# A change to a kernel

A Trainium2 kernel in Tile. Each change is traced through the code before it is run; then its result is given, and at the end why.

## The reference

~~~python
import numpy as np
import jax
import jax.numpy as jnp
def _softmax(x, axis=-1):
    return jax.nn.softmax(x, axis=axis)
def _gelu(x):
    return jax.nn.gelu(x, approximate=True)
def _silu(x):
    return jax.nn.silu(x)
def _sigmoid(x):
    return jax.nn.sigmoid(x)
def _layernorm(x, axis=-1, eps=1e-5):
    m = jnp.mean(x, axis=axis, keepdims=True)
    v = jnp.var(x, axis=axis, keepdims=True)
    return (x - m) / jnp.sqrt(v + eps)
def _scatter_add(tgt, idx, src, axis=0):
    return tgt.at[idx].add(src)
def _segment_sum(src, seg, n):
    return jax.ops.segment_sum(src, seg, n)
kernel_name = 'mk_conv_preact_d2_conv_nhwc768_6fa7ff'
def setup_inputs(seed: int = 0):
    np.random.seed(seed)
    _w = jnp.asarray
    def _rec_inputs():
        import jax
        import jax.numpy as jnp
        _gk = jax.random.key(seed)
        x = -0.0005963 + 1.001 * jax.random.normal(jax.random.fold_in(_gk, 1), (4, 32, 32, 768), jnp.float32)
        return x
    x = _rec_inputs()
    def _L0_conv_setup():
        import jax, jax.numpy as jnp
        import numpy as np
        NUM_HEADS = 12
        def _get_rel_pos(size: int, rel_pos: jnp.ndarray) -> jnp.ndarray:
            coords = jnp.arange(size)[:, None] - jnp.arange(size)[None, :] + (size - 1)
            return rel_pos[coords]
        key = jax.random.key(seed)
        ks = jax.random.split(key, 6)
        C = 768
        hd = C // NUM_HEADS
        H = W = 32
        x = jax.random.normal(ks[0], (4, H, W, C), dtype=jnp.float32)
        Wqkv = jax.random.normal(ks[1], (C, 3 * C), dtype=jnp.float32) * 0.02
        Wproj = jax.random.normal(ks[2], (C, C), dtype=jnp.float32) * 0.02
        bproj = jax.random.normal(ks[3], (C,), dtype=jnp.float32) * 0.02
        rel_pos_h = jax.random.normal(ks[4], (2 * H - 1, hd), dtype=jnp.float32) * 0.02
        rel_pos_w = jax.random.normal(ks[5], (2 * W - 1, hd), dtype=jnp.float32) * 0.02
        return {'x': x, 'Wqkv': Wqkv, 'Wproj': Wproj, 'bproj': bproj, 'rel_pos_h': rel_pos_h, 'rel_pos_w': rel_pos_w}
    _L0_conv_all = _L0_conv_setup()
    _L0_conv_in = {k: v for k, v in _L0_conv_all.items() if k in ('Wqkv', 'Wproj', 'bproj', 'rel_pos_h', 'rel_pos_w', )}
    del _L0_conv_all
    def _L1_conv_setup():
        import jax, jax.numpy as jnp
        import numpy as np
        NUM_HEADS = 12
        def _rel_index(size):
            return jnp.arange(size)[:, None] - jnp.arange(size)[None, :] + (size - 1)
        key = jax.random.key(seed)
        ks = jax.random.split(key, 7)
        B, H, W, C = (192, 14, 14, 768)
        d = C // NUM_HEADS
        L = 2 * 14 - 1
        return {'x': jax.random.normal(ks[0], (B, H, W, C), dtype=jnp.float32), 'qkv_w': jax.random.normal(ks[1], (3 * C, C), dtype=jnp.float32) * 0.02, 'qkv_b': jax.random.normal(ks[2], (3 * C,), dtype=jnp.float32) * 0.02, 'proj_w': jax.random.normal(ks[3], (C, C), dtype=jnp.float32) * 0.02, 'proj_b': jax.random.normal(ks[4], (C,), dtype=jnp.float32) * 0.02, 'rel_pos_h': jax.random.normal(ks[5], (L, d), dtype=jnp.float32) * 0.02, 'rel_pos_w': jax.random.normal(ks[6], (L, d), dtype=jnp.float32) * 0.02}
    _L1_conv_all = _L1_conv_setup()
    _L1_conv_in = {k: v for k, v in _L1_conv_all.items() if k in ('qkv_w', 'qkv_b', 'proj_w', 'proj_b', 'rel_pos_h', 'rel_pos_w', )}
    del _L1_conv_all
    return {
        "x": x,
        "L0_conv_Wqkv": _L0_conv_in["Wqkv"],
        "L0_conv_Wproj": _L0_conv_in["Wproj"],
        "L0_conv_bproj": _L0_conv_in["bproj"],
        "L0_conv_rel_pos_h": _L0_conv_in["rel_pos_h"],
        "L0_conv_rel_pos_w": _L0_conv_in["rel_pos_w"],
        "L1_conv_qkv_w": _L1_conv_in["qkv_w"],
        "L1_conv_qkv_b": _L1_conv_in["qkv_b"],
        "L1_conv_proj_w": _L1_conv_in["proj_w"],
        "L1_conv_proj_b": _L1_conv_in["proj_b"],
        "L1_conv_rel_pos_h": _L1_conv_in["rel_pos_h"],
        "L1_conv_rel_pos_w": _L1_conv_in["rel_pos_w"],
    }
def reference(x, L0_conv_Wqkv, L0_conv_Wproj, L0_conv_bproj, L0_conv_rel_pos_h, L0_conv_rel_pos_w, L1_conv_qkv_w, L1_conv_qkv_b, L1_conv_proj_w, L1_conv_proj_b, L1_conv_rel_pos_h, L1_conv_rel_pos_w):
    import jax
    import jax.numpy as jnp
    def _L0_conv_ref(x, Wqkv, Wproj, bproj, rel_pos_h, rel_pos_w):
        import jax, jax.numpy as jnp
        import numpy as np
        NUM_HEADS = 12
        def _get_rel_pos(size: int, rel_pos: jnp.ndarray) -> jnp.ndarray:
            coords = jnp.arange(size)[:, None] - jnp.arange(size)[None, :] + (size - 1)
            return rel_pos[coords]
        B, H, W, C = x.shape
        hn = NUM_HEADS
        hd = C // hn
        scale = hd ** (-0.5)
        S = H * W
        qkv = x @ Wqkv
        qkv = qkv.reshape(B, S, 3, hn, hd)
        qkv = jnp.transpose(qkv, (2, 0, 3, 1, 4)).reshape(3, B * hn, S, hd)
        q, k, v = (qkv[0], qkv[1], qkv[2])
        Rh = _get_rel_pos(H, rel_pos_h)
        Rw = _get_rel_pos(W, rel_pos_w)
        r_q = q.reshape(B * hn, H, W, hd)
        rel_h = jnp.einsum('bhwc,hkc->bhwk', r_q, Rh)
        rel_w = jnp.einsum('bhwc,wkc->bhwk', r_q, Rw)
        bias = rel_h[..., :, None] + rel_w[..., None, :]
        bias = bias.reshape(B * hn, S, S)
        scores = scale * jnp.einsum('bqc,bkc->bqk', q, k) + bias
        attn = jax.nn.softmax(scores, axis=-1)
        out = jnp.einsum('bqk,bkc->bqc', attn, v)
        out = out.reshape(B, hn, H, W, hd)
        out = jnp.transpose(out, (0, 2, 3, 1, 4)).reshape(B, H, W, C)
        return out @ Wproj + bproj
    def _L1_conv_ref(x, qkv_w, qkv_b, proj_w, proj_b, rel_pos_h, rel_pos_w):
        import jax, jax.numpy as jnp
        import numpy as np
        NUM_HEADS = 12
        def _rel_index(size):
            return jnp.arange(size)[:, None] - jnp.arange(size)[None, :] + (size - 1)
        B, H, W, C = x.shape
        d = rel_pos_h.shape[1]
        nh = C // d
        N = H * W
        scale = jnp.asarray(d, jnp.float32) ** (-0.5)
        qkv = x.reshape(B, N, C) @ qkv_w.T + qkv_b
        qkv = qkv.reshape(B, N, 3, nh, d).transpose(2, 0, 3, 1, 4).reshape(3, B * nh, N, d)
        q, k, v = (qkv[0], qkv[1], qkv[2])
        q = q * scale
        attn = jnp.einsum('bnd,bmd->bnm', q * scale, k)
        Rh = rel_pos_h[_rel_index(H)]
        Rw = rel_pos_w[_rel_index(W)]
        r_q = q.reshape(B * nh, H, W, d)
        rel_h = jnp.einsum('bhwc,hkc->bhwk', r_q, Rh)
        rel_w = jnp.einsum('bhwc,wkc->bhwk', r_q, Rw)
        attn = (attn.reshape(B * nh, H, W, H, W) + rel_h[:, :, :, :, None] + rel_w[:, :, :, None, :]).reshape(B * nh, N, N)
        attn = jax.nn.softmax(attn, axis=-1)
        out = jnp.einsum('bnm,bmd->bnd', attn, v)
        out = out.reshape(B, nh, H, W, d).transpose(0, 2, 3, 1, 4).reshape(B, H, W, C)
        out = out @ proj_w.T + proj_b
        return out
    def _gn(v, G=32, eps=1e-5):
        B_, H_, W_, C_ = v.shape
        g = v.reshape(B_, H_, W_, G, C_ // G)
        m = jnp.mean(g, axis=(1, 2, 4), keepdims=True)
        s = jnp.var(g, axis=(1, 2, 4), keepdims=True)
        return ((g - m) / jnp.sqrt(s + eps)).reshape(v.shape)
    def _ln_c(v, eps=1e-6):
        m = jnp.mean(v, axis=-1, keepdims=True)
        s = jnp.var(v, axis=-1, keepdims=True)
        return (v - m) / jnp.sqrt(s + eps)
    def _ln_t(v, eps=1e-5):
        m = jnp.mean(v, axis=-1, keepdims=True)
        s = jnp.var(v, axis=-1, keepdims=True)
        return (v - m) / jnp.sqrt(s + eps)
    def _to_tokens(v):
        B_, H_, W_, C_ = v.shape
        return v.reshape(B_, H_ * W_, C_)
    def _from_tokens(t, like):
        return t.reshape(like.shape)
    x = x + _L0_conv_ref(_gn(x), L0_conv_Wqkv, L0_conv_Wproj, L0_conv_bproj, L0_conv_rel_pos_h, L0_conv_rel_pos_w)
    x = x + _L1_conv_ref(_gn(x), L1_conv_qkv_w, L1_conv_qkv_b, L1_conv_proj_w, L1_conv_proj_b, L1_conv_rel_pos_h, L1_conv_rel_pos_w)
    return x
~~~

## The kernel

This version passes the check below.

~~~python
from contextlib import ExitStack
import concourse.bass as bass
import concourse.tile as tile
from concourse import mybir
from concourse._compat import with_exitstack
FP = mybir.dt.float32
AF = mybir.ActivationFunctionType
ALU = mybir.AluOpType
ENGINES = {getattr(mybir.EngineType, e) for e in ("PE", "DVE", "Activation", "Pool", "SP")}
P = 128
B, HW, C = 4, 32, 768
S = HW * HW
NH, D = 12, 64
NC = C // P
NT = S // P
NG, GS = 32, C // 32
EPS = 1e-5
SCALE = D ** -0.5
HALF = 512
LAYERS = 2
NP = NH // 2
FULL = 2 * HW - 1
BIG = 3.0e38
NX, NY = 2 * NC, NC + NC // 2
TOP, LOW = slice(0, D), slice(D, P)
@with_exitstack
def attention_blocks(ctx: ExitStack, tc: tile.TileContext, a: dict, out: bass.AP):
    nc = tc.nc
    PSUM = bass.MemoryType.PSUM
    const = ctx.enter_context(tc.tile_pool(name="const", bufs=1))
    wpool = ctx.enter_context(tc.tile_pool(name="weights", bufs=1))
    wopool = ctx.enter_context(tc.tile_pool(name="wo", bufs=2))
    xpool = ctx.enter_context(tc.tile_pool(name="x", bufs=1))
    apool = ctx.enter_context(tc.tile_pool(name="attn", bufs=11))
    qkpool = ctx.enter_context(tc.tile_pool(name="qk", bufs=2))
    vpool = ctx.enter_context(tc.tile_pool(name="v", bufs=3))
    scpool = ctx.enter_context(tc.tile_pool(name="sc", bufs=6))
    tbpool = ctx.enter_context(tc.tile_pool(name="tb", bufs=3))
    ptpool = ctx.enter_context(tc.tile_pool(name="pt", bufs=2))
    relpool = ctx.enter_context(tc.tile_pool(name="rel", bufs=3))
    iopool = ctx.enter_context(tc.tile_pool(name="io", bufs=4))
    small = ctx.enter_context(tc.tile_pool(name="small", bufs=4))
    dram = ctx.enter_context(tc.tile_pool(name="scratch", bufs=1, space=bass.MemoryType.DRAM))
    dram2 = ctx.enter_context(tc.tile_pool(name="scratch2", bufs=2, space=bass.MemoryType.DRAM))
    ps_s = ctx.enter_context(tc.tile_pool(name="ps_s", bufs=2, space=PSUM))
    ps_m = ctx.enter_context(tc.tile_pool(name="ps_m", bufs=2, space=PSUM))
    mid = [dram.tile([C, S], FP, tag=f"mid{b}", name=f"mid{b}") for b in range(B)]
    srcs = [[a["x"][b] for b in range(B)], mid]
    dsts = [mid, [out[b] for b in range(B)]]
    images = [(l, b) for l in range(LAYERS) for b in range(B)]
    NI = len(images)
    NPAIR = NI * NP
    w_of, wo_of = {}, {}
    tiles = [xpool.tile([P, HALF], FP, tag=f"x{k}", name=f"x{k}") for k in range(NX + NY)]
    x_of, y_of = {0: tiles[:NX]}, {0: tiles[NX:]}
    def make_room(im):
        x, y = x_of[im - 1], y_of[im - 1]
        x_of[im] = spare(im - 1) + y[:3]
        y_of[im] = y[3:NC] + x[NC:]
    def spare(im):
        return y_of[im][NC:] + x_of[im][:NC]
    def load_x(im, c, i, to=None):
        l, b = images[im]
        to = x_of[im][i * NC + c] if to is None else to
        nc.sync.dma_start(
            out=to, in_=srcs[l][b][c * P : (c + 1) * P, i * HALF : (i + 1) * HALF]
        )
    def load_w(g, which):
        im, pair = divmod(g, NP)
        if which == 2:
            w = wpool.tile([P, NC, 2 * P], FP, tag="wv", name=f"wv_{g}")
            src = a[f"wv{images[im][0]}"][pair // 2]
        else:
            w = wpool.tile([P, NC, P], FP, tag=f"w{which}", name=f"w_{g}_{which}")
            src = a[f"wqk{images[im][0]}"][pair, which]
        w_of[g, which] = w
        nc.sync.dma_start(out=w, in_=src.rearrange("p (c o) -> p c o", c=NC))
    for c in range(NC):
        for i in range(2):
            load_x(0, c, i)
    for which in range(3):
        load_w(0, which)
    tabs = {}
    def load_table(l):
        tabs[l] = const.tile([P, 2, 2 * HW], FP, tag="tab", name=f"tab{l}")
        nc.gpsimd.memset(tabs[l], 0.0)
        for i, ax in enumerate("hw"):
            src = a[f"rel{ax}{l}"]
            nc.sync.dma_start(out=tabs[l][:, i, FULL - src.shape[1] : FULL], in_=src)
    def scale_table(l):
        tab = tabs[l]
        for i, ax in enumerate("hw"):
            n = a[f"rel{ax}{l}"].shape[1]
            if n < FULL:
                nc.gpsimd.tensor_copy(
                    tab[:, i, : FULL - n],
                    tab[:, i, FULL - n : FULL - n + 1].to_broadcast([P, FULL - n]),
                )
        nc.gpsimd.tensor_scalar(tab, tab, 1.0 / SCALE, None, ALU.mult)
        tabs[l] = tab.rearrange("p a r -> p (a r)")
    load_table(0)
    scale_table(0)
    bo = []
    for l in range(LAYERS):
        t = const.tile([P, NC], FP, tag=f"bo{l}", name=f"bo{l}")
        nc.sync.dma_start(out=t, in_=a[f"bo{l}"])
        bo.append(t)
    bqkv = const.tile([P, 3, NP], FP, tag="bqkv", name="bqkv")
    nc.sync.dma_start(out=bqkv, in_=a["bqkv1"].rearrange("p (k n) -> p k n", k=3))
    mv_of = {
        im: const.tile([P, NC, 2], FP, tag=f"mv{im}", name=f"mv_{im}") for im in range(NI)
    }
    half_stats = {}
    def stats(im, c, i, x):
        if i == 0:
            half_stats[im] = small.tile([P, 2, 6], FP, tag="st", name=f"st_{im}_{c}")
        st = half_stats[im]
        nc.vector.bn_stats(st[:, i, :], x)
        if i == 1:
            nc.vector.bn_aggr(mv_of[im][:, c, :], st.rearrange("p i s -> p (i s)"))
    def norm(im):
        per = dram2.tile([C, 2], FP, tag="per", name=f"per_{im}")
        back = dram2.tile([C, 2], FP, tag="back", name=f"back_{im}")
        g = small.tile([NG, 2, GS, 2], FP, tag="g", bufs=1, name=f"g_{im}")
        st = small.tile([NG, 2, 6], FP, tag="gst", bufs=1, name=f"gst_{im}")
        mv = small.tile([NG, 3, 2], FP, tag="gmv", bufs=1, name=f"gmv_{im}")
        nrm = small.tile([P, NC, 2], FP, tag="nrm", bufs=2, name=f"nrm_{im}")
        queue = nc.sync if im else nc.scalar
        def gather():
            queue.dma_start(out=per.rearrange("(c p) s -> p c s", p=P), in_=mv_of[im])
        def by_group():
            queue.dma_start(out=g[:, 0, :, :], in_=per.rearrange("(g k) s -> g k s", k=GS))
        def groups():
            for k in range(2):
                nc.vector.bn_stats(st[:, k, :], g[:, 0, :, k])
                nc.vector.bn_aggr(mv[:, k, :], st[:, k, :])
            nc.vector.tensor_scalar(mv[:, 2, 0:1], mv[:, 0, 1:2], mv[:, 1, 0:1], EPS, ALU.add, ALU.add)
            nc.scalar.activation(mv[:, 2, 1:2], mv[:, 2, 0:1], AF.Sqrt)
        def inverses():
            nc.vector.reciprocal(mv[:, 2, 0:1], mv[:, 2, 1:2])
            for k, x in enumerate((mv[:, 0, 0:1], mv[:, 2, 0:1])):
                nc.vector.tensor_copy(g[:, 1, :, k], x.to_broadcast([NG, GS]))
            queue.dma_start(out=back.rearrange("(g k) s -> g k s", k=GS), in_=g[:, 1, :, :])
        def spread():
            queue.dma_start(out=nrm, in_=back.rearrange("(c p) s -> p c s", p=P))
        def apply(c, i):
            x = x_of[im][i * NC + c]
            nc.vector.tensor_scalar(
                x, x, nrm[:, c, 0:1], nrm[:, c, 1:2], ALU.subtract, ALU.mult
            )
        return {1: gather, 2: by_group, 4: groups, 5: inverses, 7: spread}, apply
    qk_of, v_of, rel_of, t_of = {}, {}, {}, {}
    def plain(g):
        return g % NP == 0 or g == 1
    def add(to, t, x, bias=None):
        if bias is None:
            nc.vector.tensor_tensor(to, t, x, ALU.add)
        else:
            nc.vector.scalar_tensor_tensor(to, t, bias, x, ALU.add, ALU.add)
    def project_in(g, unit):
        im, pair = divmod(g, NP)
        xs, ys = x_of[im], y_of[im]
        if unit == 0:
            for which in range(2):
                tag = "qk"[which]
                qk_of[g, which] = qkpool.tile([P, S], FP, tag=tag, name=f"{tag}_{g}")
        if plain(g):
            which, i = divmod(unit, 2)
            w, x = w_of[g, which], xs[i * NC : (i + 1) * NC]
        else:
            w, x = (
                (w_of[g, 0], xs[:NC]), (w_of[g, 4], ys[NC:]),
                (w_of[g, 3], xs[NC:]), (w_of[g, 1], ys[:NC]),
            )[unit]
        t = ps_m.tile([P, 2, HALF], FP, tag="m", name=f"pj_{g}_{unit}")
        for c in range(len(x)):
            for a in range(2):
                rows = slice(a * D, (a + 1) * D)
                nc.tensor.matmul(
                    t[:, a, :], lhsT=w[rows, c, :], rhs=x[c][rows, :],
                    start=(c == 0), stop=(c == len(x) - 1),
                )
            if c < len(x) - 1:
                yield True
        q = [
            qk_of[g, 0][:, i * HALF : (i + 1) * HALF].rearrange("p (m a) -> p m a", a=4)
            for i in range(2)
        ]
        k = qk_of[g, 1].rearrange("p (a m) -> p a m", a=4)
        k = [k[:, :, i * P : (i + 1) * P] for i in range(2)]
        u = [t[:, a, :].rearrange("p (m a) -> p m a", a=4) for a in range(2)]
        t = [x.rearrange("p m a -> p a m") for x in u]
        bias = [None, None]
        if images[im][0]:
            bias = [bqkv[:, which, pair : pair + 1] for which in range(2)]
        if plain(g):
            to = k[i]
            if which == 0:
                to, t = q[i], u
            if images[im][0] == 0:
                nc.scalar.copy(to, t[0])
            else:
                nc.scalar.activation(to, t[0], AF.Identity, bias=bias[which])
            add(to, t[1], to)
        elif unit == 0:
            nc.scalar.copy(k[0], t[0])
            add(q[0], u[1], k[0].rearrange("p a m -> p m a"), bias[0])
        elif unit == 1:
            add(k[0], t[0], k[0])
            add(k[0], t[1], k[0])
        elif unit == 2:
            add(k[1], t[0], k[0])
            add(q[1], u[1], k[1].rearrange("p a m -> p m a"), bias[0])
        else:
            add(k[1], t[0], k[1], bias[1])
            add(k[0], t[0], k[0], bias[1])
            nc.vector.tensor_tensor(k[0], k[0], t[1], ALU.subtract)
        if unit in ((0, 1) if plain(g) else (0, 2)):
            (later if g else mid).append(lambda: positions(g, 1 if unit else 0))
        if g + 1 < NPAIR:
            if unit == (1 if plain(g) else 0):
                later.append(lambda: load_w(g + 1, 0))
            if unit == 3:
                early.append(lambda: load_w(g + 1, 1))
        yield True
    def sum_weights(g):
        w = w_of[g, 0], w_of[g, 1]
        w3 = w_of[g, 3] = wpool.tile([P, NC, P], FP, tag="w3", name=f"w_{g}_3")
        w4 = w_of[g, 4] = wpool.tile([P, NC // 2, P], FP, tag="w4", name=f"w_{g}_4")
        def first():
            nc.scalar.copy(w3[TOP], w[1][LOW])
        def second():
            nc.gpsimd.tensor_tensor(w3[TOP], w3[TOP], w[1][TOP], ALU.add)
            nc.gpsimd.tensor_tensor(w3[LOW], w3[TOP], w[0][TOP], ALU.subtract)
            nc.scalar.copy(w4[TOP], w3[LOW, :3])
            nc.scalar.copy(w4[LOW], w3[LOW, 3:])
            nc.gpsimd.tensor_tensor(w3[LOW], w[0][LOW], w3[LOW], ALU.subtract)
            nc.gpsimd.tensor_tensor(w[1][TOP], w[0][TOP], w[1][TOP], ALU.subtract)
        return first, second
    def sum_input(im, n):
        xs, ys = x_of[im], y_of[im]
        def of(c):
            return (xs[c], xs[NC + c], ys[c], ys[NC + c % 3]) if 0 <= c < NC else 4 * [None]
        a, b, y, z = of(n)
        if a is not None:
            nc.scalar.copy(y[LOW], b[TOP])
        a, b, y, z = of(n - 1)
        if a is not None:
            nc.gpsimd.tensor_tensor(y[TOP], b[LOW], y[LOW], ALU.subtract)
        a, b, y, z = of(n - 2)
        if a is not None:
            half = TOP if n - 2 < 3 else LOW
            nc.vector.tensor_tensor(z[half], y[TOP], a[TOP], ALU.add)
            if n - 2 < 3:
                nc.scalar.copy(y[LOW], z[TOP])
        a, b, y, z = of(n - 3)
        if a is not None:
            nc.vector.tensor_tensor(y[LOW], (y if n - 3 < 3 else z)[LOW], a[LOW], ALU.subtract)
        for c in range(3 * n - 18, 3 * n - 15) if n in (6, 7) else ():
            a, b, y, z = of(c)
            (nc.gpsimd if c in (0, 3, 4) else nc.vector).tensor_tensor(
                b[TOP], b[TOP], a[TOP], ALU.subtract
            )
    def project_values(g, i):
        im, pair = divmod(g, NP)
        xs, w = x_of[im], w_of[g, 2]
        if i == 0:
            for h in range(2):
                v_of[g + h] = vpool.tile([P, NT, P], FP, tag="v", name=f"v_{g + h}")
        t = ps_m.tile([P, 2, 2, 2 * P], FP, tag="m", name=f"pv_{g}_{i}")
        for k in range(2):
            at = 2 * (i % 2) + k
            for c in range(NC):
                for a in range(2):
                    rows = slice(a * D, (a + 1) * D)
                    nc.tensor.matmul(
                        t[:, a, k, :],
                        lhsT=xs[i // 2 * NC + c][rows, at * P : (at + 1) * P], rhs=w[rows, c, :],
                        start=(c == 0), stop=(c == NC - 1),
                    )
                if c % 2 and (k, c) != (1, NC - 1):
                    yield True
        for h in range(2):
            to = v_of[g + h][:, 2 * i : 2 * i + 2, :]
            cols = slice(h * P, (h + 1) * P)
            part = v_of[g + h][:, 2 * i + 4 : 2 * i + 6, :] if i < 2 and g else to
            if i < 2 or g == 0:
                nc.scalar.copy(part, t[:, 0, :, cols])
            else:
                nc.vector.tensor_tensor(to, t[:, 0, :, cols], to, ALU.add)
            nc.vector.tensor_tensor(to, t[:, 1, :, cols], part, ALU.add)
        if i == 3 and g + 2 < NPAIR:
            later.append(lambda: load_w(g + 2, 2))
        yield True
    def positions(g, i):
        l = images[g // NP][0]
        q = qk_of[g, 0]
        if i == 0:
            t_of[g] = dram2.tile([S, 2 * P], FP, tag="tdr", name=f"tdr_{g}")
        ps = ps_m.tile([P, 2, 4, P], FP, tag="m", name=f"tp_{g}_{i}")
        for j in range(4):
            for h in range(2):
                rows = slice(h * D, (h + 1) * D)
                at = 4 * i + j
                nc.tensor.matmul(
                    ps[:, h, j, :], lhsT=q[rows, at * P : (at + 1) * P], rhs=tabs[l][rows, :],
                    start=True, stop=True,
                )
        td = t_of[g]
        for k in range(2):
            if g + 1 < NPAIR:
                t = iopool.tile([P, 2, 2, P], FP, tag="res", name=f"t_{g}_{i}_{k}")
            else:
                t = spare(g // NP)[4 + 2 * i + k].rearrange("p (j h r) -> p j h r", j=2, h=2)
            nc.scalar.copy(t, ps[:, :, 2 * k : 2 * k + 2, :].rearrange("p h j r -> p j h r"))
            at = (2 * i + k) * 2 * P
            nc.scalar.dma_start(
                out=td[at : at + 2 * P, :].rearrange("(j p) r -> p j r", p=P),
                in_=t.rearrange("p j h r -> p j (h r)"),
            )
        if i == 1:
            later.append(lambda: diagonals(g))
    def diagonals(g):
        td = t_of[g]
        rel_of[g] = []
        for half in range(2):
            rel = relpool.tile([P, 2, 2, NT // 2, HW], FP, tag="rel", name=f"rel_{g}_{half}")
            rel_of[g].append(rel)
            for h in range(2):
                for ax in range(2):
                    for y in range(4):
                        step = P * 2 * P - (4 if ax == 0 else 0)
                        at = HW * y * 2 * P + h * P + HW - 1 + 2 * HW * ax - (y if ax == 0 else 0)
                        src = bass.AP(
                            td.tensor, td.offset + at + half * (NT // 2) * step,
                            [[2 * P - ax, HW], [step, NT // 2], [1, HW]],
                        )
                        (nc.scalar if h and not g else nc.sync).dma_start(
                            out=rel[32 * y : 32 * y + 32, h, ax, :, :], in_=src
                        )
    sc_of, st_of, tb_of, pt_of, attn_of = {}, {}, {}, {}, {}
    def biases(g, n):
        rel, m = rel_of[g][n // 4], n % 4
        for h in range(2):
            sc = scpool.tile([P, HW, HW], FP, tag="sc", name=f"sc_{g}_{n}_{h}")
            sc_of[g, n, h] = sc
            shape = [P, 4, 8, HW]
            nc.gpsimd.tensor_tensor(
                sc.rearrange("p (a k) (u l) -> p a l (k u)", a=4, l=8),
                rel[:, h, 0, m, :].unsqueeze(1).unsqueeze(2).to_broadcast(shape),
                rel[:, h, 1, m, :].rearrange("p (l a) -> p a l", a=4).unsqueeze(3).to_broadcast(shape),
                ALU.add,
            )
    def scores(g, n):
        q, k = qk_of[g, 0], qk_of[g, 1]
        ps = [ps_s.tile([P, S], FP, tag="s", name=f"s_{g}_{n}_{h}") for h in range(2)]
        for i in range(2):
            cols = slice(i * HALF, (i + 1) * HALF)
            for h in range(2):
                rows = slice(h * D, (h + 1) * D)
                nc.tensor.matmul(
                    ps[h][:, cols], lhsT=q[rows, n * P : (n + 1) * P], rhs=k[rows, cols],
                    start=True, stop=True,
                )
        scale = SCALE if g // NP < B else SCALE * SCALE
        st = small.tile([P, 3, 2], FP, tag="sm", name=f"sm_{g}_{n}")
        st_of[g, n] = st
        for h in range(2):
            sc = sc_of[g, n, h].rearrange("p k j -> p (k j)")
            nc.vector.tensor_tensor_reduce(
                out=sc, in0=ps[h], in1=sc, scale=-scale, scalar=BIG, op0=ALU.add, op1=ALU.min,
                accum_out=st[:, 0, h : h + 1],
            )
            nc.scalar.activation(
                sc, sc, AF.Exp, bias=st[:, 0, h : h + 1], scale=-1.0,
                accum_out=st[:, 1, h : h + 1],
            )
    def divide(g, n):
        st = st_of[g, n]
        nc.vector.reciprocal(st[:, 2, :], st[:, 1, :])
        for h in range(2):
            sc = sc_of[g, n, h].rearrange("p k j -> p (k j)")
            if h == 0:
                nc.gpsimd.tensor_scalar(sc, sc, st[:, 2, h : h + 1], 1.0, ALU.mult, ALU.mult)
            else:
                nc.scalar.activation(sc, sc, AF.Copy, scale=st[:, 2, h : h + 1])
    def turn(g, n):
        quarter, j = divmod(n, 2)
        for h in range(2):
            if j == 0:
                tb_of[h] = tbpool.tile([P, HW, 2, HW], FP, tag="tb", name=f"tb_{g}_{n}_{h}")
            tb = tb_of[h]
            nc.vector.transpose(tb[:, :, j, :], sc_of[g, n, h])
            if j == 1:
                td = dram2.tile([P, S * 2], FP, tag=f"td{h}", name=f"td_{g}_{n}_{h}")
                nc.sync.dma_start(out=td, in_=tb.rearrange("p k n i -> p (k n i)"))
                (behind if quarter % 2 else behind2).append(
                    lambda queue=None, h=h, td=td: read_back(g, quarter, h, td, queue)
                )
    def read_back(g, quarter, h, td, queue=None):
        pt = ptpool.tile([P, 4, NT, 2 * HW], FP, tag=f"pt{h}", name=f"pt_{g}_{quarter}_{h}")
        pt_of[g, quarter, h] = pt
        (queue or nc.sync).dma_start(
            out=pt.rearrange("p r k t -> p r (k t)"),
            in_=td.rearrange("(r j) (a t) -> (j a) r t", r=4, a=4),
        )
    def weigh(g, quarters):
        half, first = divmod(quarters[0], 2)
        if first == 0:
            attn_of[g, half] = apool.tile([P, HALF], FP, tag="attn", name=f"attn_{g}_{half}")
        n = len(quarters)
        av = ps_m.tile([P, S], FP, tag="m", name=f"av_{g}_{quarters[0]}")[:, : n * 2 * P]
        for at, quarter in enumerate(quarters):
            for k in range(NT):
                for h in range(2):
                    rows = slice(h * D, (h + 1) * D)
                    nc.tensor.matmul(
                        av[rows, at * 2 * P : (at + 1) * 2 * P], lhsT=v_of[g][:, k, rows],
                        rhs=pt_of[g, quarter, h][:, :, k, :], start=(k == 0), stop=(k == NT - 1),
                    )
        at = first * 2 * P
        to = attn_of[g, half][:, at : at + n * 2 * P].rearrange("p (q n r i) -> p q r n i", q=n, n=2, r=4)
        av = av.rearrange("p (q r n i) -> p q r n i", q=n, n=2, r=4)
        im, pair = divmod(g, NP)
        if images[im][0] == 0:
            nc.vector.tensor_copy(to, av)
        else:
            for q in range(n):
                nc.vector.tensor_scalar(to[:, q], av[:, q], bqkv[:, 2, pair : pair + 1], None, ALU.add)
    def cuts(im):
        return [0, NC // 2, NC] if im + 1 < NI else [0, NC // 2, NC - 1, NC]
    parts = [
        (im, p, o, i) for im in range(NI) for p in range(2 if im + 1 < NI else 1)
        for o in range(NC) for i in range(2)
    ]
    place = {part: at for at, part in enumerate(parts)}
    part_of, res_of = {}, {}
    fetched = [0, 0]
    def fetch(upto):
        while fetched[0] <= min(upto, len(parts) - 1):
            im, p, o, i = parts[fetched[0]]
            c0, c1 = cuts(im)[p : p + 2]
            if i == 0:
                w = wopool.tile([P, NC // 2, P], FP, tag="wo", name=f"wo_{im}_{p}_{o}")
                nc.sync.dma_start(
                    out=w[:, : c1 - c0, :],
                    in_=a[f"wo{images[im][0]}"][o][:, c0 * P : c1 * P].rearrange(
                        "p (c o) -> p c o", o=P
                    ),
                )
                for c in range(c0, c1):
                    wo_of[im, o, c] = w[:, c - c0, :]
            fetched[0] += 1
        while fetched[1] <= min(upto, len(parts) - 1):
            im, p, o, i = parts[fetched[1]]
            l, b = images[im]
            if (p, o, i) == (0, 0, 0) and im + 1 < NI:
                part_of[im] = dram2.tile([C, S], FP, tag="part", name=f"part_{im}")
            if im + 1 < NI or 2 * o + i < 4:
                res = iopool.tile([P, HALF], FP, tag="res", name=f"res_{im}_{p}_{o}_{i}")
            else:
                res = spare(im)[2 * o + i - 4]
            res_of[im, p, o, i] = res
            src = srcs[l][b] if p == 0 else part_of[im]
            nc.sync.dma_start(out=res, in_=src[o * P : (o + 1) * P, i * HALF : (i + 1) * HALF])
            fetched[1] += 1
    def fetch_last():
        l = images[NI - 1][0]
        src = a[f"wo{l}"].rearrange("o p (c k) -> c p o k", c=NC)
        for c in range(NC // 2, NC):
            w = wpool.tile([P, NC, P], FP, tag=("w0", "w1", "w3")[c - 3], name=f"w_last_{c}")
            nc.sync.dma_start(out=w, in_=src[c])
            for o in range(NC):
                wo_of[NI - 1, o, c] = w[:, o, :]
    def project_out(im, p, o, i):
        l, b = images[im]
        end = im + 1 == NI
        rows = slice(o * P, (o + 1) * P)
        cols = slice(i * HALF, (i + 1) * HALF)
        c0, c1 = cuts(im)[p : p + 2]
        t = ps_m.tile([P, S], FP, tag="m", name=f"o_{im}_{p}_{o}_{i}")[:, :HALF]
        for c in range(c0, c1):
            nc.tensor.matmul(
                t, lhsT=wo_of[im, o, c], rhs=attn_of[im * NP + c, i],
                start=(c == c0), stop=(c == c1 - 1),
            )
            if c < c1 - 1:
                yield True
        to = res_of[im, 0 if end else p, o, i]
        if p == 0:
            res = res_of[im, p, o, i]
            nc.vector.scalar_tensor_tensor(to, t, bo[l][:, o : o + 1], res, ALU.add, ALU.add)
        else:
            nc.vector.tensor_tensor(to, t, to, ALU.add)
        if p == 1 and l + 1 < LAYERS:
            stats(im + B, o, i, to)
        dst = (part_of[im] if p == 0 and not end else dsts[l][b])[rows, cols]
        if not end:
            early.append(lambda: nc.sync.dma_start(out=dst, in_=to))
        elif p == 2:
            nc.sync.dma_start(out=dst, in_=to)
        if i == 1 and (im, p, o, i) in place:
            if end and o > 1:
                fetch(place[im, p, o, i] + 4)
        yield True
    early, mid, later, behind, behind2 = [], [], [], [], []
    def run(todo):
        while todo:
            todo.pop(0)()
    def prepare(g):
        todo = [
            (project_in(g, unit), NC // 2 if unit == 1 and not plain(g) else NC)
            for unit in range(4) if g < NPAIR
        ]
        if g % 2:
            return todo + [(project_values(g - 1, i), NC) for i in (2, 3)]
        return todo + [(project_values(g, i), NC) for i in (0, 1) if g < NPAIR]
    def put_out(im, p, groups):
        c0, c1 = cuts(im)[p : p + 2]
        return [(project_out(im, p, at // 2, at % 2), c1 - c0) for at in groups]
    def take(groups, n):
        while groups and n > 0:
            group, count = groups[0]
            if next(group, None) is None:
                groups.pop(0)
            else:
                groups[0] = (group, count - 1)
                n -= 1
        while groups and groups[0][1] == 0:
            for _ in groups.pop(0)[0]:
                pass
    with tc.manual_schedule(engines=ENGINES):
        for c in range(NC):
            for i in range(2):
                stats(0, c, i, x_of[0][i * NC + c])
        stages, apply = norm(0)
        for n in sorted(stages):
            stages[n]()
        for i in range(2):
            for c in range(NC):
                apply(c, i)
        todo = prepare(0)
        take(todo, 2 * NC)
        mid.pop(0)()
        take(todo, NC)
        mid.pop(0)()
        later.pop()()
        take(todo, 2 * NC)
        run(early)
        run(later)
        biases(0, 0)
        scores(0, 0)
        divide(0, 0)
        biases(0, 1)
        units = [(g, n) for g in range(NPAIR) for n in range(NT)]
        for at, (g, n) in enumerate(units):
            im, pair = divmod(g, NP)
            end = im + 1 == NI
            if n == 0:
                shares = [6, 6, 0, 6, 12, 6, 0, 12] if g + 1 >= NPAIR or plain(g + 1) else [9, 6, 0, 6, 6, 6, 0, 12]
                ins = (todo if at == 0 else []) + prepare(g + 1)
                if pair < 3:
                    if at == 0:
                        shares = [12, 6, 0, 6, 12, 6, 0, 0]
                    todo = ins + (put_out(im - 1, 1, range(4 * pair, 4 * pair + 4)) if im else [])
                elif pair < NP - 1:
                    todo = ins + put_out(im, 0, range(4 * pair - 12, 4 * pair - 8))
                    if pair == 3 and not end:
                        stages, apply = norm(im + 1)
                else:
                    todo = ins + put_out(im, 0, range(8, 12))
                    if end:
                        fetch_last()
                        todo += put_out(im, 1, range(12)) + put_out(im, 2, range(0, 12, 2))
                        shares = [6, 6, 0, 6, 6, 2, 0, 4]
            if pair == 4 and not end:
                if n == 0:
                    make_room(im + 1)
                for c in range(3 * n - 3, 3 * n) if 1 <= n <= 4 else ():
                    load_x(im + 1, c % NC, c // NC)
            if (im, pair) == (B - 1, 4) and n in (5, 7):
                (load_table if n == 5 else scale_table)(1)
            run(early)
            early, later = later, early
            upto = 4 * (pair % 3) + 3
            if n == 5 and (im, pair) >= (0, 3):
                fetch(place[((im, 0) if pair >= 3 else (im - 1, 1)) + divmod(upto, 2)])
            ask = [divmod(g + 3, NP)] if n == 1 else []
            if im == 0 and pair < 3:
                ask = [(0, 2 * pair + n // 4)] if n in (1, 4) else []
            for im2, c in ask if im < B else ():
                for i in range(2):
                    if im2 + 1 < B:
                        x = iopool.tile([P, HALF], FP, tag="res", name=f"x_{im2 + 1}_{c}_{i}")
                        load_x(im2 + 1, c, i, x)
                        later.append(lambda im=im2 + 1, c=c, i=i, x=x: stats(im, c, i, x))
            if at + 2 < len(units):
                biases(*units[at + 2])
            if at + 1 < len(units):
                scores(*units[at + 1])
            run(behind)
            behind, behind2 = behind2, behind
            if pair == 3 and n in stages and not end:
                stages[n]()
            share = shares[n]
            first = 3 if n == NT - 1 else 2 if end and pair == NP - 1 and n in (3, 4) else 0
            first = min(first, share)
            take(todo, first)
            share -= first
            turn(g, n)
            if at + 1 < len(units):
                divide(*units[at + 1])
            if pair == 4 and not end:
                for c in {2: (0, 1), 4: (2, 3), 6: (4, 5, 6), 7: range(7, NX)}.get(n, ()):
                    apply(c % NC, c // NC)
            if g + 2 < NPAIR and not plain(g + 2) and n in (6, 7):
                if n == 6:
                    sums = sum_weights(g + 2)
                sums[n - 6]()
            if pair == NP - 1 and not end:
                sum_input(im + 1, n)
            elif g == 0 or pair == 0 and n == 0:
                sum_input(im, n if g == 0 else NT)
            elif g == 1 and n == 0:
                sum_input(0, NT)
            take(todo, share)
            if n == 6:
                weigh(g, (0, 1))
            elif n == 2 and g:
                weigh(g - 1, (2, 3))
        for read in behind:
            read(nc.scalar)
        take(todo, 12)
        for quarter in (2, 3):
            weigh(NPAIR - 1, (quarter,))
        todo = put_out(NI - 1, 2, range(1, 12, 2))
        take(todo, len(todo))
def kernel(
    x, L0_conv_Wqkv, L0_conv_Wproj, L0_conv_bproj, L0_conv_rel_pos_h, L0_conv_rel_pos_w,
    L1_conv_qkv_w, L1_conv_qkv_b, L1_conv_proj_w, L1_conv_proj_b, L1_conv_rel_pos_h,
    L1_conv_rel_pos_w,
):
    import concourse.bacc as bacc
    import numpy as np
    from concourse.bass_utils import run_bass_kernel_spmd
    def by_pair(w):
        w = w.reshape(NC, P, 3, NP, P)[:, :, :2]
        return w.transpose(3, 2, 1, 0, 4).reshape(NP, 2, P, NC * P)
    def by_two(w):
        w = w[:, 2 * C :].reshape(NC, P, NP // 2, 2 * P)
        return w.transpose(2, 1, 0, 3).reshape(NP // 2, P, NC * 2 * P)
    def by_output(w):
        return w.reshape(NC, P, NC, P).transpose(2, 1, 0, 3).reshape(NC, P, NC * P)
    def table(r):
        r = np.asarray(r)[::-1].T
        return np.concatenate([r, r], axis=0)
    arrays = {
        "x": np.asarray(x).reshape(B, S, C).transpose(0, 2, 1),
        "wqk0": by_pair(np.asarray(L0_conv_Wqkv)),
        "wqk1": by_pair(np.asarray(L1_conv_qkv_w).T),
        "wv0": by_two(np.asarray(L0_conv_Wqkv)),
        "wv1": by_two(np.asarray(L1_conv_qkv_w).T),
        "wo0": by_output(np.asarray(L0_conv_Wproj)),
        "wo1": by_output(np.asarray(L1_conv_proj_w).T),
        "bqkv1": np.asarray(L1_conv_qkv_b).reshape(3 * NP, P).T,
        "bo0": np.asarray(L0_conv_bproj).reshape(NC, P).T,
        "bo1": np.asarray(L1_conv_proj_b).reshape(NC, P).T,
        "relh0": table(L0_conv_rel_pos_h),
        "relw0": table(L0_conv_rel_pos_w),
        "relh1": table(L1_conv_rel_pos_h),
        "relw1": table(L1_conv_rel_pos_w),
    }
    arrays = {n: np.ascontiguousarray(v) for n, v in arrays.items()}
    nc = bacc.Bacc("TRN2", target_bir_lowering=False, num_devices=1)
    aps = {n: nc.dram_tensor(f"in_{n}", v.shape, FP, kind="ExternalInput").ap() for n, v in arrays.items()}
    out = nc.dram_tensor("out", (B, C, S), FP, kind="ExternalOutput").ap()
    with tile.TileContext(nc) as tc:
        attention_blocks(tc, aps, out)
    r = run_bass_kernel_spmd(nc, [{f"in_{n}": v for n, v in arrays.items()}], core_ids=[0])
    got = r.results[0]["out"]
    return np.ascontiguousarray(got.transpose(0, 2, 1)).reshape(B, HW, HW, C)
~~~

## The check

Each version is built for the chip and then run in the instruction-level simulator with its race detector on. The run must end, and the outputs must be finite and agree with the reference within bounds. A version can fail by a data race, a semaphore race, a deadlock, NaN or inf, wrong values, a read of memory that it has not written, or a refusal by the build. The simulator fills memory that was never written with NaN and refuses most reads of bytes that still belong to an earlier tile. Tile gives a tile its slot at its first write; tiles of one tag take their slots in the order in which the code first writes them, while other ready work may be reordered; a deadlock over slots is found when the kernel is built.

## Change 1, to the kernel above

~~~diff
--- before.py
+++ after.py
@@ -37,7 +37,8 @@
     scpool = ctx.enter_context(tc.tile_pool(name="sc", bufs=6))
     tbpool = ctx.enter_context(tc.tile_pool(name="tb", bufs=3))
     ptpool = ctx.enter_context(tc.tile_pool(name="pt", bufs=2))
-    relpool = ctx.enter_context(tc.tile_pool(name="rel", bufs=3))
+    rel0pool = ctx.enter_context(tc.tile_pool(name="rel0", bufs=3))
+    rel1pool = ctx.enter_context(tc.tile_pool(name="rel1", bufs=2))
     iopool = ctx.enter_context(tc.tile_pool(name="io", bufs=4))
     small = ctx.enter_context(tc.tile_pool(name="small", bufs=4))
     dram = ctx.enter_context(tc.tile_pool(name="scratch", bufs=1, space=bass.MemoryType.DRAM))
@@ -166,18 +167,19 @@
                 qk_of[g, which] = qkpool.tile([P, S], FP, tag=tag, name=f"{tag}_{g}")
         if plain(g):
             which, i = divmod(unit, 2)
-            w, x = w_of[g, which], xs[i * NC : (i + 1) * NC]
+            w, x = 2 * [w_of[g, which]], xs[i * NC : (i + 1) * NC]
         else:
+            w0, w1, w3 = w_of[g, 0], w_of[g, 1], w_of[g, 3]
             w, x = (
-                (w_of[g, 0], xs[:NC]), (w_of[g, 4], ys[NC:]),
-                (w_of[g, 3], xs[NC:]), (w_of[g, 1], ys[:NC]),
+                ((w0, w0), xs[:NC]), ((w0, w3[:, 3:]), ys[NC:]),
+                ((w3, w0), xs[NC:]), ((w1, w1), ys[:NC]),
             )[unit]
         t = ps_m.tile([P, 2, HALF], FP, tag="m", name=f"pj_{g}_{unit}")
         for c in range(len(x)):
             for a in range(2):
                 rows = slice(a * D, (a + 1) * D)
                 nc.tensor.matmul(
-                    t[:, a, :], lhsT=w[rows, c, :], rhs=x[c][rows, :],
+                    t[:, a, :], lhsT=w[a][rows, c, :], rhs=x[c][rows, :],
                     start=(c == 0), stop=(c == len(x) - 1),
                 )
             if c < len(x) - 1:
@@ -205,6 +207,7 @@
         elif unit == 0:
             nc.scalar.copy(k[0], t[0])
             add(q[0], u[1], k[0].rearrange("p a m -> p m a"), bias[0])
+            sum_weights_last(g)
         elif unit == 1:
             add(k[0], t[0], k[0])
             add(k[0], t[1], k[0])
@@ -218,25 +221,25 @@
         if unit in ((0, 1) if plain(g) else (0, 2)):
             (later if g else mid).append(lambda: positions(g, 1 if unit else 0))
         if g + 1 < NPAIR:
-            if unit == (1 if plain(g) else 0):
+            if unit == (1 if plain(g) else 2):
                 later.append(lambda: load_w(g + 1, 0))
             if unit == 3:
                 early.append(lambda: load_w(g + 1, 1))
         yield True
     def sum_weights(g):
-        w = w_of[g, 0], w_of[g, 1]
+        w0, w1 = w_of[g, 0], w_of[g, 1]
         w3 = w_of[g, 3] = wpool.tile([P, NC, P], FP, tag="w3", name=f"w_{g}_3")
-        w4 = w_of[g, 4] = wpool.tile([P, NC // 2, P], FP, tag="w4", name=f"w_{g}_4")
         def first():
-            nc.scalar.copy(w3[TOP], w[1][LOW])
+            nc.scalar.copy(w3[TOP], w1[LOW])
         def second():
-            nc.gpsimd.tensor_tensor(w3[TOP], w3[TOP], w[1][TOP], ALU.add)
-            nc.gpsimd.tensor_tensor(w3[LOW], w3[TOP], w[0][TOP], ALU.subtract)
-            nc.scalar.copy(w4[TOP], w3[LOW, :3])
-            nc.scalar.copy(w4[LOW], w3[LOW, 3:])
-            nc.gpsimd.tensor_tensor(w3[LOW], w[0][LOW], w3[LOW], ALU.subtract)
-            nc.gpsimd.tensor_tensor(w[1][TOP], w[0][TOP], w[1][TOP], ALU.subtract)
+            nc.gpsimd.tensor_tensor(w3[TOP], w3[TOP], w1[TOP], ALU.add)
+            nc.gpsimd.tensor_tensor(w3[LOW], w3[TOP], w0[TOP], ALU.subtract)
+            nc.gpsimd.tensor_tensor(w1[TOP], w0[TOP], w1[TOP], ALU.subtract)
         return first, second
+    def sum_weights_last(g):
+        w0, w3 = w_of[g, 0], w_of[g, 3]
+        nc.scalar.copy(w0[TOP, :3], w3[LOW, :3])
+        nc.gpsimd.tensor_tensor(w0[LOW], w0[LOW], w3[LOW], ALU.subtract)
     def sum_input(im, n):
         xs, ys = x_of[im], y_of[im]
         def of(c):
@@ -296,7 +299,8 @@
         l = images[g // NP][0]
         q = qk_of[g, 0]
         if i == 0:
-            t_of[g] = dram2.tile([S, 2 * P], FP, tag="tdr", name=f"tdr_{g}")
+            t_of[g] = dram2.tile([S, P], FP, tag="tdr", name=f"tdr_{g}")
+            rel_of[g] = [None, None, rel1pool.tile([P, 2, NT, HW], FP, tag="rel1", name=f"rel1_{g}")]
         ps = ps_m.tile([P, 2, 4, P], FP, tag="m", name=f"tp_{g}_{i}")
         for j in range(4):
             for h in range(2):
@@ -306,49 +310,46 @@
                     ps[:, h, j, :], lhsT=q[rows, at * P : (at + 1) * P], rhs=tabs[l][rows, :],
                     start=True, stop=True,
                 )
-        td = t_of[g]
-        for k in range(2):
-            if g + 1 < NPAIR:
-                t = iopool.tile([P, 2, 2, P], FP, tag="res", name=f"t_{g}_{i}_{k}")
-            else:
-                t = spare(g // NP)[4 + 2 * i + k].rearrange("p (j h r) -> p j h r", j=2, h=2)
-            nc.scalar.copy(t, ps[:, :, 2 * k : 2 * k + 2, :].rearrange("p h j r -> p j h r"))
-            at = (2 * i + k) * 2 * P
-            nc.scalar.dma_start(
-                out=td[at : at + 2 * P, :].rearrange("(j p) r -> p j r", p=P),
-                in_=t.rearrange("p j h r -> p j (h r)"),
-            )
+        if g + 1 < NPAIR:
+            t = iopool.tile([P, 4, 2, D], FP, tag="res", name=f"t_{g}_{i}")
+        else:
+            t = spare(g // NP)[4 + i].rearrange("p (j h r) -> p j h r", j=4, h=2)
+        nc.scalar.copy(t, ps[:, :, :, D:].rearrange("p h j r -> p j h r"))
+        nc.scalar.dma_start(
+            out=t_of[g][i * HALF : (i + 1) * HALF, :].rearrange("(j p) r -> p j r", p=P),
+            in_=t.rearrange("p j h r -> p j (h r)"),
+        )
+        def rows_axis():
+            rel = rel_of[g][i] = rel0pool.tile([P, 2, 4, HW], FP, tag="rel0", name=f"rel0_{g}_{i}")
+            for j in range(4):
+                for y in range(4):
+                    of, at = slice(32 * y, 32 * y + 32), HW - 1 - 4 * (4 * i + j) - y
+                    nc.scalar.copy(rel[of, :, j, :], ps[of, :, j, at : at + HW])
+        last.append(rows_axis)
         if i == 1:
             later.append(lambda: diagonals(g))
     def diagonals(g):
         td = t_of[g]
-        rel_of[g] = []
-        for half in range(2):
-            rel = relpool.tile([P, 2, 2, NT // 2, HW], FP, tag="rel", name=f"rel_{g}_{half}")
-            rel_of[g].append(rel)
-            for h in range(2):
-                for ax in range(2):
-                    for y in range(4):
-                        step = P * 2 * P - (4 if ax == 0 else 0)
-                        at = HW * y * 2 * P + h * P + HW - 1 + 2 * HW * ax - (y if ax == 0 else 0)
-                        src = bass.AP(
-                            td.tensor, td.offset + at + half * (NT // 2) * step,
-                            [[2 * P - ax, HW], [step, NT // 2], [1, HW]],
-                        )
-                        (nc.scalar if h and not g else nc.sync).dma_start(
-                            out=rel[32 * y : 32 * y + 32, h, ax, :, :], in_=src
-                        )
+        for h in range(2):
+            for y in range(4):
+                src = bass.AP(
+                    td.tensor, td.offset + HW * y * P + h * D + HW - 1,
+                    [[P - 1, HW], [P * P, NT], [1, HW]],
+                )
+                (nc.scalar if h and not g else nc.sync).dma_start(
+                    out=rel_of[g][2][32 * y : 32 * y + 32, h, :, :], in_=src
+                )
     sc_of, st_of, tb_of, pt_of, attn_of = {}, {}, {}, {}, {}
     def biases(g, n):
-        rel, m = rel_of[g][n // 4], n % 4
+        rel0, rel1 = rel_of[g][n // 4][:, :, n % 4, :], rel_of[g][2][:, :, n, :]
         for h in range(2):
             sc = scpool.tile([P, HW, HW], FP, tag="sc", name=f"sc_{g}_{n}_{h}")
             sc_of[g, n, h] = sc
             shape = [P, 4, 8, HW]
             nc.gpsimd.tensor_tensor(
                 sc.rearrange("p (a k) (u l) -> p a l (k u)", a=4, l=8),
-                rel[:, h, 0, m, :].unsqueeze(1).unsqueeze(2).to_broadcast(shape),
-                rel[:, h, 1, m, :].rearrange("p (l a) -> p a l", a=4).unsqueeze(3).to_broadcast(shape),
+                rel0[:, h, :].unsqueeze(1).unsqueeze(2).to_broadcast(shape),
+                rel1[:, h, :].rearrange("p (l a) -> p a l", a=4).unsqueeze(3).to_broadcast(shape),
                 ALU.add,
             )
     def scores(g, n):
@@ -503,7 +504,7 @@
             if end and o > 1:
                 fetch(place[im, p, o, i] + 4)
         yield True
-    early, mid, later, behind, behind2 = [], [], [], [], []
+    early, mid, later, last, behind, behind2 = [], [], [], [], [], []
     def run(todo):
         while todo:
             todo.pop(0)()
@@ -542,8 +543,10 @@
         todo = prepare(0)
         take(todo, 2 * NC)
         mid.pop(0)()
+        run(last)
         take(todo, NC)
         mid.pop(0)()
+        run(last)
         later.pop()()
         take(todo, 2 * NC)
         run(early)
@@ -557,7 +560,7 @@
             im, pair = divmod(g, NP)
             end = im + 1 == NI
             if n == 0:
-                shares = [6, 6, 0, 6, 12, 6, 0, 12] if g + 1 >= NPAIR or plain(g + 1) else [9, 6, 0, 6, 6, 6, 0, 12]
+                shares = [6, 6, 0, 6, 12, 6, 0, 12] if g + 1 >= NPAIR or plain(g + 1) else [6, 9, 0, 6, 6, 6, 0, 12]
                 ins = (todo if at == 0 else []) + prepare(g + 1)
                 if pair < 3:
                     if at == 0:
@@ -610,20 +613,24 @@
             turn(g, n)
             if at + 1 < len(units):
                 divide(*units[at + 1])
+            run(last)
             if pair == 4 and not end:
                 for c in {2: (0, 1), 4: (2, 3), 6: (4, 5, 6), 7: range(7, NX)}.get(n, ()):
+                    if n == 7 and c % 2 == 0:
+                        take(todo, 3)
+                        share -= 3
                     apply(c % NC, c // NC)
             if g + 2 < NPAIR and not plain(g + 2) and n in (6, 7):
                 if n == 6:
-                    sums = sum_weights(g + 2)
-                sums[n - 6]()
+                    combine = sum_weights(g + 2)
+                combine[n - 6]()
+            take(todo, share)
             if pair == NP - 1 and not end:
                 sum_input(im + 1, n)
-            elif g == 0 or pair == 0 and n == 0:
-                sum_input(im, n if g == 0 else NT)
-            elif g == 1 and n == 0:
-                sum_input(0, NT)
-            take(todo, share)
+            elif g == 0:
+                sum_input(0, n)
+            elif g == 1 and n == 0 or pair == 0 and n == 0:
+                sum_input(im, NT)
             if n == 6:
                 weigh(g, (0, 1))
             elif n == 2 and g:
~~~

### Trace

1. The hunks, in order.
 - Pools: `rel` (3 bufs) becomes `rel0` (3) and `rel1` (2).
 - `project_in`: the stationary operand becomes a pair indexed by `a`. Unit 1 reads `w0` and `w3` in place of `w4`, and unit 2 reads `w0` beside `w3`.
 - Unit 0 now calls `sum_weights_last(g)`. `load_w(g + 1, 0)` moves from unit 0 to unit 2 for non-plain pairs.
 - `sum_weights` loses tag `w4`. The new function rewrites `w0[TOP, :3]` and `w0[LOW]`.
 - `positions`: the DRAM tile is halved to `[S, P]`. Only columns `D:` go out, and `rows_axis` copies the rest from PSUM, queued on `last`.
 - `diagonals` and `biases` follow the new layout.
 - `shares` for non-plain pairs changes from `[9, 6, 0, ...]` to `[6, 9, 0, ...]`.
 - The main loop gains `run(last)`, takes inside the `apply` loop, and a `sum_input` moved behind `take(todo, share)`.

2. Space. The old `rel` tile is 2·2·4·32·4 = 2048 bytes, times 3 = 6144. The new tiles are 1024·3 + 2048·2 = 7168. The removed `w4` frees 3·128·4 = 1536. The total shrinks by 512 bytes.

3. Are the Strassen weights still the same?
 - After `second`, `w3[LOW]` holds the sum that `w4` used to copy.
 - `sum_weights_last` writes `w0[TOP, :3]` from `w3[LOW, :3]`. Unit 1 with `a=0` reads `w0[TOP, c]`, c = 0..2, which is the old `w4[TOP]`.
 - With `a=1` it reads `w3[LOW, 3 + c]`, the old `w4[LOW]`.
 - Unit 2 reads `w3[TOP]`, and `w0[LOW]` minus `w3[LOW]`, the old rewritten `w3[LOW]`.
 - `w0` is rewritten only after unit 0's matmuls in code order, and `w1[TOP]` was formed earlier in `second`. The algebra agrees.

4. Is `w0` reloaded in time and not too early? With shares 6, 9, unit 0 (6 counts) ends at n=0. Units 1 (3) and 2 (6) end at n=1. Unit 2 appends the load to `later`, the swap comes at n=2, and it is issued at n=3, after the last read of `w0`. `sum_weights` first needs it at n=6. Both ends hold.

5. Can `rows_axis` hold a slot of tag `m` too long?
 - `positions(·, 0)` runs at n=2 and `positions(·, 1)` at n=3.
 - At n=2 and n=3 `first` is 0 except in the last pair, where no positions remain. No generator is half done, since 15 (or 12) counts end on a unit boundary.
 - So `run(last)` comes before any further `m` tile is written. In the prologue `run(last)` follows each `mid.pop(0)()`, and `later.pop()()` still takes `diagonals`, appended last.

6. Indices of the relative tables.
 - `at = HW - 1 - 4 * (4 * i + j) - y` runs from 31 down to 31−28−3 = 0, so `at + HW` is at most 63. This is the old offset with step −4 per block.
 - The other axis starts at `HW - 1` inside the 64 exported columns with stride `P - 1`, matching the old `2 * P - 1` walk.
 - The copies start at partitions 0, 32, 64 and 96, and ScalarE may read PSUM. `diagonals` runs at n=4 and `biases(g+1, 0)` at n=6, so both writers precede the read.
 - Third `rel0` slot: `rel0_{g+1,1}` at n=3 reuses that of `rel0_{g,0}`, last read by `biases(g, 3)`, issued at n=1.

7. The moved `sum_input`. At pair 0, n=0 of a later image it finishes `z` after unit 0 of pair 1, which reads only `xs[:NC]`. Unit 1 reads `z` at n=1. At pair 5 the later place changes `b[TOP]` only at n=6, 7, after the plain units. This closes.

8. Unit 1 now runs one step later. Does anything overwrite its moving operand `ys[NC:]` in that step? Pair 4 of image 0 (g=4):
 - `prepare(5)` is non-plain, so `shares[0]` is 6 and `shares[1]` is 9.
 - n=0: `make_room(1)` sets `x_of[1] = spare(0) + y[:3]`, and `spare(0)` begins with `y_of[0][NC:]`. Hence `x_of[1][0..2]` are the very tiles `y_of[0][6..8]`, the three `z` tiles. `take(todo, 6)` then emits unit 0 of g=5 and nothing else.
 - n=1: `for c in range(3 * n - 3, 3 * n) if 1 <= n <= 4` gives c = 0, 1, 2. `load_x(im + 1, c % NC, c // NC)` writes raw image 1 into those three tiles.
 - Later in the same step, `take(todo, share)` with share 9 emits unit 1 of g=5: `((w0, w3[:, 3:]), ys[NC:])`.

9. Could another line keep the old bytes? The x tiles are allocated once, with unique tags, so no new slot is involved. `ys = y_of[im]` still names image 0's list, which `make_room` does not alter. In code order the load stands before the matmul, so the tracked dependency makes the matmul wait for the load. Unit 1 reads image 1's unnormalised channels every time. With the old share of 9, unit 1 was emitted at n=0, before the load.

10. Neighbours of that overwrite.
 - n=2 and n=3 load into `xs[:6]`, whose reader, unit 0, is done at n=0. n=4 loads `ys[:3]`, whose reader, unit 3, ends at n=3. Only unit 1 is hit.
 - The takes inside `apply` at n=7 fire for c = 8 and 10, 6 counts, leaving 12−3−6 = 3; the total holds.

11. Consequence. Unit 1's result goes into `k[0]` by `add(k[0], t[0], k[0])` and `add(k[0], t[1], k[0])`. Then units 2 and 3 carry it into `q[1]` and both halves of `k`. Pair 5 (heads 10 and 11) therefore gets wrong queries and keys in images 0 to 6; the last image is spared by `not end`. The raw input is finite and of unit scale, so no NaN arises. The accesses are ordered and to written memory, so neither a race nor an uninitialised read is involved.

12. Weighing. The build and slot order look sound, and no competing fault was found. The overwrite in step 8 is certain on every schedule. The one doubt is size: attention adds a small term to a unit-scale residual, so a loose bound could hide two wrong heads. The forecast is finite wrong values.

Verdict before the run: it gives wrong values (chance of passing: 10 in 100).

### Result

The version gave wrong values.

~~~text
output 0 (4, 32, 32, 768): relative error 7.021e-02 (under 2e-2 is asked for); farthest at (1, 30, 7, 247): -2.1378426551818848 for -1.558229684829712
~~~

## Trying a fix

Step 8 of the trace found it: relative error 7.021e-02, farthest at (1, 30, 7, 247), is finite output from unit 1 of pair 5 reading ys[NC:] after load_x. The share list [6, 9, ...] set it off; at pair 4, unit 1 must again be emitted at n=0.

~~~diff
--- before.py
+++ after.py
@@ -562,4 +562,6 @@
             if n == 0:
                 shares = [6, 6, 0, 6, 12, 6, 0, 12] if g + 1 >= NPAIR or plain(g + 1) else [6, 9, 0, 6, 6, 6, 0, 12]
+                if pair == 4:
+                    shares = [9, 6] + shares[2:]
                 ins = (todo if at == 0 else []) + prepare(g + 1)
                 if pair < 3:
~~~

At pair 4 the first two shares become 9 and 6, so units 0 and 1 precede the n=1 loads and unit 2 still ends at n=1. Unit 0 still ends at n=0, the first two shares still sum to 15 and the later shares are unchanged, so positions, weight loads and the takes between apply calls keep their steps. Unit 1 only follows sum_weights_last more closely, and tracked dependencies cover that. No space is added. A second hidden numerical fault is the remaining risk, and looks small. Chance of passing: 91 in 100.

The patched version passed the check.

The run confirms that the 9, 6 split at pair 4 meets the bound; the patched version was not run on a chip. The patch cures the fault: unit 1 again precedes the refill in program order. It gives up the change's 6, 9 split at that pair, also in the last image, where `make_room` and `load_x` do not run. The code shows no other pair that needs it.

## Why change 1 failed

The rule comes from the code: a buffer reused through the same tile, with no new slot involved, must be refilled after its last reader in code order. For a write and a read of the same bytes of one tile Tile keeps the order in which the code writes them, so such a refill placed too early gives a wrong value without a race. Before the change the first share of 9 put unit 1 before the refill, and Tile made the refill wait for it; no dependency chooses which of the two the code writes first. A chip would compute the same wrong values, since the order is in the program (not run).

The trace in hindsight. The cause was reached. Steps 8 and 9 decided it and hold: the first gives the refill before the reader, the second rules out a race.

Recounted: pool bytes 6144 to 7168 less 1536 gives −512; shares sum to 45 against 21 + 12 + 12 counts; offsets run 31 to 0; the n=7 takes leave 12−3−6 = 3.

Step 7 has a false detail, "it finishes `z`": `sum_input(im, NT)` reaches only the branch `of(n - 3)` with c = 5, which writes `y[LOW]` from `z[LOW]`. `z` was already complete after the call with n=7. That `y` tile is read by unit 3, at n=3, so the step's conclusion stands.

The doubt in step 12, whether two wrong heads exceed the bound, is settled: they do. Steps 2 to 7 found no other fault, and the patched version keeps the lines that they examined and passes, with the share list overridden only at pair 4.

To carry over. When a change moves work to a later step of a hand-made schedule, list the buffers that work reads and check, step by step, which refill under another name (here through `make_room` and `spare`) is now emitted before it.
